# A change to a kernel

A Trainium2 kernel in Tile for eight cores. Each change is traced through the code before it is run; then its result is given, and at the end why.

## The inputs

From the reference program:

~~~python
kernel_name = 'mk_flamingo_gated_d1_seqx_r4_8085e8'
~~~

The reference program's inputs, by name, type and shape, before any split over the cores:

~~~text
x: bfloat16 [32, 100, 512]
ctx_1024: bfloat16 [32, 361, 256]
g_xattn: bfloat16 [1]
g_ffn: bfloat16 [1]
L0_xattn_Wq: bfloat16 [512, 2048]
L0_xattn_Wk: bfloat16 [256, 2048]
L0_xattn_Wv: bfloat16 [256, 2048]
L0_xattn_Wo: bfloat16 [2048, 512]
L0_xattn_gq: bfloat16 [128]
L0_xattn_gk: bfloat16 [128]
L0_ffn_w_gate: bfloat16 [2048, 512]
L0_ffn_w_up: bfloat16 [2048, 512]
L0_ffn_w_down: bfloat16 [512, 2048]
~~~

## The kernel

This version passes the check below.

~~~python
import math
import concourse.bass as bass
import concourse.tile as tile
from concourse import mybir
from concourse.masks import make_identity
F32 = mybir.dt.float32
BF16 = mybir.dt.bfloat16
ACT = mybir.ActivationFunctionType
ALU = mybir.AluOpType
AX = mybir.AxisListType
ALL = ("core_a", "core_b", "hbm")
GROUPS = [list(range(8))]
MAGIC = 12582912.0
SHIFT, BOUND = 50.0, 120.0
NB, S, SKV, DIM, CD, H, D, FF = 4, 100, 361, 512, 256, 16, 128, 2048
CH = [(0, 128), (128, 128), (256, 105)]
NBUF = {"k": 2, "s": 2, "a": 2, "m": 1, "w": 1}
ORDER = """
l0 l0 fw l0 c0 c0:v k0.3 k0.3:a k0.3:g k0.2 k0.2:a l0 l0 gn l0:v k0.1 k0.1:v k0.1:g k0.0 gn gn gn k0.0:a q0 q0:a
k0.2:a k1.2 k1.2:v th k1.1 k1.1:v q0:a th k1.0 j0 j0 k1.0:a j0 k1.3 q1 n0.1 th k1.1:v gn gn k1.3:v j0 j0 th q1:a q1:a
k2.0 th k2.0:v n0.2 k0.0:g n0.0 n0.3 k1.3:v i0 i0 k1.0:g k2.0:g k2.2 k2.2:v s0.2 j1 j1 q2 n1.1 n1.0 s0.0 q2:v k1.2:v
k2.1 j1 s0.2 j1 s0.0 k2.3 n1.3 n1.2 k2.1:a l1 l2 k2.1:v k2.2:g s0.1 k3.0 k2.3:a l1 i1 l1 k3.0:a k2.3:g s0.1 n2.2 s0.3
s0.3 d0:g k3.1 k3.1:a k3.1:g d0:g k3.2 n2.1 n2.3 n2.0 q3 j1 l1 q2:v l1 j2 c1 k3.3 l3 q3:a j2 i2 j2 k3.2:a i1 l1:v c1:v
s1.0 j2 k3.3:v s1.0 k4.1 k4.1:a s1.2 q4 s1.2 j2 b0 k3.0:g k4.3 s1.1 n3.1 s1.3 l2 q4:a wa q3:v wa j3 s1.1 k4.3:a k3.3:g
n3.3 k4.2 p0 k3.2:g n3.2 c2 k4.0 n3.0 s1.3 i2 p0:a j3 q4:g i3 k4.3:g k4.1:g wa k4.2:a b0 c2:v wa wa r0 wa r0:v s2.2 j4
p1 k5.3 s2.1 n4.3 o0 n4.1 wa k4.2:g k4.0:a s2.2 j3 p1:v k5.3:v o0 r1 r1:v wb d1:v k4.0:g d1:g s2.0 k5.1 l2 s2.1 k5.0
j3 l2 j3 wb wb q5 s2.3 k5.1:a s2.0 k5.0:a j4 q5:a k6.0 q6 b1 n4.0 i3 s2.3 k6.0:a l3 j4 q6:a s3.0 n4.2 i4 k5.2 wo0.0
k5.1:g n5.1 s3.2 k5.2:a s3.0 k5.0:g k5.3:g j4 n5.3 k6.1 s3.1 k6.3 n5.0 b1 j4 i4 s3.2 k6.1:a s3.1 d2:g k5.2:g d2:g q5:a
o1 l2 p2 p2:a o1 k6.3:a l2:a q6:g s3.3 q7 k6.2 q7:a s3.3 r2 s4.1 wc0 wc1 wc0 wc2 wc1 wc2 k7.0 r2:a k6.2:a k7.0:a s4.1
n5.2 k6.1:g k6.2:g d3:v b2 s4.0 j5 wo0.1 d3:g i5 s4.0 k7.1 q7:g k6.0:g k7.0:g k6.3:g j5 k7.1:a k7.1:g b2 wc3 r3 wc0
s4.3 k7.2 wc0:a j5 r3:a i5 s4.3 k8.0 j6 s4.2 o2 s4.2 k7.2:v p3 o2 k7.3 j5 wc1 j6 p3:a wc2 wc1:a wc2:a k7.3:a k8.0:v j5
q8 b3 wc4 wc3 q8:a b3 c3 n6.2 c3:a n6.1 n6.3 s5.2 s5.2 wo0.2 s5.0 k8.1 n6.0 wc3 s5.0 l3 o3 s5.1 j6 i6 k8.0:a s5.1 r4
k7.3:a r4:a wc3:v q8:g k8.2 s5.3 o3 wc5 wc4 k8.1:v wc5 k7.2:g d4:g d4:g p4 wc4 n7.0 j7 j6 k8.3 n7.1 n7.2 i6 s5.3 p4:a
k8.3:a k8.2:a wc4:v j6 n7.3 wc5 wc5:v wd fp r5 r5:a s6.0 b4 s6.2 wo0.3 k9.1 s6.0 j7 j7 i7 k9.1:a wt0:a i7 s6.2 d5:g q9
j8 k9.0 k9.0:a k9.3 s6.1 n8.0 s6.1 k9.3:a b4 k8.2:g k8.3:g k9.0:g k8.1:g q9:v l3 j7 j7 o4 s6.3 k9.2 s6.3 o4 n8.2 p5
d5:v n8.3 s7.2 b5 k9.2:v s7.0 k10.0 j8 s7.2 p5:v b5 wo1.0 n8.1 s7.3 q9:g d6:g k9.1:g s7.0 k10.0:a k9.3:a k10.1 k10.1:a
i8 d6:g q10 s7.3 wt0 j9 n9.1 p6 k9.2:v q10:a n9.2 ln0 ln0 s7.1 i8 j8 j8 p6:a s7.1 k10.3 k10.3:a d7:g q11 j8 r6 l3 s8.1
q10:g ln0 ln0 ln0 ln0 ln0 ln0 ln0 ln0 j9 q11:a r6:a l3:a o5 o5 b6 s8.1 n9.0 k10.2 s8.3 k11.2 k10.2:a ln0 k11.2:a s8.3
s8.0 n9.3 i9 k10.1:g r7 k11.0 wo1.1 k12.0 s8.2 k11.0:a r7:a k12.0:a i9 j9 s8.0 b6 ln0 k10.0:v k10.3:g k10.2:g q11:g
d7:g n10.1 o6 o6 k11.1 j9 j10 k11.3 j9 xq0 s8.2 k11.3:v k11.1:v p7 xq0:a j10 p7:a b7 s9.3 s9.3 n10.0 s9.1 k12.2 n10.3
s9.1 k12.2:a g0.0 s9.0 wo1.2 o7 g0.0 j10 g0.0 g0.0 s9.0 s9.2 n10.2 g0.6 i10 s9.2 k11.2:g d8:v b7 o7 wo1.3 j11 r8
k11.1:v j11 g0.6 j11 g0.6 g0.0 k11.0:v k12.0:a wt1:v g0.0 r8:a g0.6 j10 wt1 ln1 j10 ln1 g0.6 ln1 i10 g0.1 n11.0 g0.1
g0.1 g0.1 g0.1 g0.4 g0.4 g0.6 p8 ln1 g0.4 p8:a ln1 g0.4 q12 q12:a g0.1 g0.1 g0.4 ln1 g0.4 k12.3 d8:g k12.3:a p9 p9:a
b8 s10.3 s10.3 g0.3 g0.3 b8 g0.2 g0.3 g0.2 k13.0 q13 s10.0 n11.1 o8 s10.1 n11.2 k13.0:v g0.3 g0.2 g0.2 q13:a g0.2
s10.0 o8 g0.2 r9 s10.1 q12:g d9:g k11.3:g n11.3 i11 j11 s10.2 r9:a s10.2 k13.2 n12.0 k12.1 k12.1:a ln1 g0.3 d9:g j11
ln1 q13:g k12.3:g ln1 g0.3 g0.3 q14 s11.3 p10 i11 q14:a k13.2:a s11.3 p10:a b9 s11.2 j12 j12 j12 k13.1 k13.1:a g0.5
g0.5 s11.2 d10:g k12.1:g k12.2:g k13.2:g d10:g k13.0:g n12.2 n12.3 o9 k14.0 k13.3 k14.0:a s11.1 s11.0 b9 ln1 o9 j12
k14.1 r10 k13.3:a s11.1 s11.0 k13.1:g d11:g q14:g d11:g j12 g0.6 g0.3 b10 g0.7 s12.2 s12.0 n12.1 r10:a k14.1:a g0.5
b10 i12 g0.7 k13.3:a g0.5 i12 g0.7 g0.5 g0.5 g0.7 g0.7 ln1 k15.1 r11 n13.2 j13 n13.0 n13.1 p11 n13.3 r11:v g0.7 ln1
wo2.0 b11 k14.3 k15.1:a p11:a i13 j13 s12.2 k14.3:a s12.0 wo2.1 k14.2 xq1 k14.2:a xq1:a k15.3 s12.1 o10 s12.1 j13
k15.3:a b11 g1.6 g1.6 g1.6 o11 o10 g0.5 g0.7 o11 g0.7 g0.5 s12.3 wo2.2 j13 wo2.3 k14.2:g k14.1:g k14.3:g k14.0:a g1.6
i13 s12.3 wt2:a j14 g1.6 g0.7 h0 j13 g1.6 h0 g1.6 h0 k15.0 wt2 k15.2 ln2 hb0 x0.0 ln2 hb0 ln2 x0.0 x0.2 k15.0:a j14
k15.2:a g1.1 g1.1 g1.1 g1.1 g1.1 ln2 g1.0 g1.0 j14 g1.2 g1.2 q15 r12 g1.0 g1.2 g1.0 q15:a g1.2 ln2 r12:a x0.1 g1.1 ln2
x0.2 g1.0 x0.3 g1.2 g1.0 ln2 g1.2 ln2 g1.3 g1.3 g1.3 g1.3 g1.3 n14.2 n14.1 n14.3 s13.3 j14 n14.0 s13.3 i14 s13.0 ln2
g1.3 j14 g1.3 x0.3 p12 g1.1 x0.1 ln2 p12:v d12:g q15:g g1.7 s13.0 s13.1 g1.7 s13.1 i14 y0.0 s13.2 g1.4 s13.2 j15
k15.0:g d12:g s14.2 b12 n15.0 y0.1 k15.3:g n15.3 s14.0 y0.2 g1.7 ln2 g1.4 g1.7 s14.2 j15 s14.0 g1.4 j15 b12 ln2 y0.3
yt0:a s14.1 o12 o12 s14.3 j15 s14.1 g1.4 s14.3 g1.5 g1.5 g1.3 g1.7 p13 yt0 g1.4 j15 g1.7 g1.4 ob0 p13:a g1.5 g1.5 g1.5
g1.7 g1.5 k15.2:g d13:g d13:g k15.1:g xq2 r13 r13:a xq2:a n15.1 n15.2 p14 p14:a b13 s15.1 d14:g se0 d14:g g2.7 s15.0
g2.2 r14 i15 g2.7 i15 s15.0 g2.7 r14:a s15.1 b13 g1.5 b14 s15.3 s15.2 s15.3 g2.2 s15.2 g2.2 d15:g d15:g g2.2 g2.7
wo3.0 o13 g1.7 g1.5 b14 o14 g1.7 o13 o14 h1 h1 g2.7 g2.2 g2.7 g2.2 h1 p15 r15 p15:a b15 g2.6 r15:a g2.6 g2.6 o15 hb1
wo3.1 g2.1 b15 wo3.2 g2.6 g2.6 x1.1 o15 wo3.3 x1.2 g2.6 g2.1 g2.1 g2.1 g2.1 x1.1 g2.1 g2.3 g2.3 ln3 ln3 ln3 g2.3 g2.0
g2.0 g2.3 ln3 ln3 ln3 g2.3 ln3 g2.3 ln3 g2.0 g2.0 g2.0 ln3 g2.0 ln3 ln3 ok x1.0 ok x1.0 g2.1 x1.2 ln3 x1.3 x1.3 g2.5
g2.4 g2.4 g2.5 g2.5 g2.5 g2.3 hb1 g2.6 g2.5 g2.5 g2.4 g2.4 g2.4 g2.4 y1.0 y1.1 y1.2 y1.3 yt1:a ok xq3 yt1 ob1 se1
xq3:a g3.0 st g3.0 g2.3 g2.5 g2.7 g2.5 g2.7 g2.7 g3.6 g3.0 g3.6 h2 g3.4 g3.6 h2 h2 hb2 hb2 x2.1 x2.0 x2.1 x2.0 g3.3
g3.2 x2.3 x2.3 x2.2 g3.3 x2.2 g3.4 g3.2 g3.2 g3.4 g3.3 g3.3 g3.6 y2.0 y2.1 y2.2 y2.3 yt2:a g0.1 g3.2 g2.0 g3.4 g3.1
yt2 ob2 se2 g3.1 g3.1 g3.1 g3.3 g3.5 g3.7 g3.5 g3.5 g3.5 g3.5 h3 g3.7 g3.7 g3.7 h3 h3 h3 hb3 x3.0 x3.0 x3.1 x3.1 x3.2
x3.2 x3.3 x3.3 hb3 y3.0256 y3.1256 y3.2256 y3.3256 ob3.256 se3.256 y3.00 g0.4 g3.0 g1.2 g2.1 g0.0 g2.4 g3.1 g0.2 g1.1
ok y3.10 y3.20 g1.0 g2.2 ok g1.4 y3.30 ob3.0 se3.0 ok
"""
def input_shard_spec():
    return {
        "x": (ALL, None, None),
        "ctx_1024": (ALL, None, None),
        "L0_ffn_w_gate": (ALL, None),
        "L0_ffn_w_up": (ALL, None),
        "L0_ffn_w_down": (None, ALL),
    }
def kernel(tc: tile.TileContext, ins: dict, outs: list) -> None:
    nc = tc.nc
    V, A, P, T, SY = nc.vector, nc.scalar, nc.gpsimd, nc.tensor, nc.sync
    x, ctx = ins["x"], ins["ctx_1024"]
    out = outs[0]
    with tc.sbuf_pool(name="pp", bufs=1) as pp, tc.psum_pool(name="psum", bufs=1) as ps:
        wpool = tc.sbuf_pool(name="wp", bufs=1)
        wp = wpool.__enter__()
        def bank(tag, shape, dt=F32):
            return ps.tile(shape, dt, tag=tag, name="ps_" + tag, bufs=NBUF[tag])
        A.preload_act_table_set("natural_log_exp_and_others")
        x_sb = pp.tile([S, NB, DIM], BF16, name="x_sb")
        wo = pp.tile([128, H, DIM], BF16, name="wo")
        gat = pp.tile([128, 8, 3072], BF16, name="gat")
        loc = wp.tile([128, 3072], BF16, name="loc")
        wq = pp.tile([128, 4, H * D], BF16, name="wq")
        wk = pp.tile([128, 2, H * D], BF16, name="wk")
        wv = pp.tile([128, 2, H * D], BF16, name="wv")
        ctxn = pp.tile([128, NB, 3, CD], BF16, name="ctxn")
        ctxTs = {}
        xnT = pp.tile([128, 4, NB, S], BF16, name="xnT")
        g2 = pp.tile([128, 2], BF16, name="g2")
        gs = pp.tile([128, 1], F32, name="gs")
        gg = pp.tile([128, 2], BF16, name="gg")
        tgx = pp.tile([128, 2], F32, name="tgx")
        ws = pp.tile([128, 3], F32, name="ws")
        idq = pp.tile([S, S], F32, name="idq")
        fl = pp.tile([128, 2], F32, name="fl")
        soc = pp.tile([128, 2], F32, name="soc")
        cst = pp.tile([128, 4], F32, name="cst")
        wgn = wp.tile([128, 2, DIM], BF16, name="wgn")
        wun = wp.tile([128, 2, DIM], BF16, name="wun")
        wdn = wp.tile([128, 4, 256], BF16, name="wdn")
        dens = pp.tile([S, NB, 16], BF16, name="dens")
        gsf = pp.tile([128, 1], F32, name="gsf")
        gb = pp.tile([128, 1], F32, name="gb")
        bad = pp.tile([128, 1], F32, name="bad")
        okc = pp.tile([S, 8, 1], F32, name="okc")
        flag = pp.tile([1, 1], mybir.dt.int32, name="flag")
        mcx = pp.tile([S, NB], F32, name="mcx")
        x1 = pp.tile([S, NB, DIM], F32, name="x1")
        identf = pp.tile([128, 128], F32, name="identf")
        identb = pp.tile([128, 128], BF16, name="identb")
        make_identity(nc, identb[:])
        V.tensor_copy(identf[:], identb[:])
        wqv = ins["L0_xattn_Wq"][:, :].rearrange("(c p) n -> p c n", p=128)
        wkv = ins["L0_xattn_Wk"][:, :].rearrange("(c p) n -> p c n", p=128)
        wvv = ins["L0_xattn_Wv"][:, :].rearrange("(c p) n -> p c n", p=128)
        def ld_ctx(b, e):
            e.dma_start(out=ctxn[:, b, 0:2, :], in_=ctx[b, 0:256, :].rearrange("(j p) c -> p j c", p=128))
            e.dma_start(out=ctxn[0:105, b, 2, :], in_=ctx[b, 256:361, :])
        def ld_w(t, v, g):
            SY.dma_start(out=t[:, :, g * 512:(g + 1) * 512], in_=v[:, :, g * 512:(g + 1) * 512])
        ld_ctx(0, SY)
        A.dma_start(out=x_sb[:, 0, :], in_=x[0, :, :])
        ld_w(wk, wkv, 0)
        ld_w(wq, wqv, 0)
        A.dma_start(out=g2[:, 0:1], in_=ins["L0_xattn_gq"][:].rearrange("(p o) -> p o", o=1))
        A.dma_start(out=g2[:, 1:2], in_=ins["L0_xattn_gk"][:].rearrange("(p o) -> p o", o=1))
        ld_w(wk, wkv, 1)
        ld_w(wq, wqv, 1)
        ld_w(wv, wvv, 0)
        ld_w(wk, wkv, 2)
        ld_w(wq, wqv, 2)
        ld_w(wv, wvv, 1)
        SY.dma_start(out=x_sb[:, 1:4, :], in_=x[1:4, :, :].rearrange("b s d -> s b d"))
        ld_w(wk, wkv, 3)
        ld_w(wq, wqv, 3)
        ld_w(wv, wvv, 2)
        ld_ctx(1, SY)
        ld_w(wv, wvv, 3)
        SY.dma_start(out=wgn[:], in_=ins["L0_ffn_w_gate"][:, :].rearrange("(j p) c -> p j c", p=128))
        SY.dma_start(out=wun[:], in_=ins["L0_ffn_w_up"][:, :].rearrange("(j p) c -> p j c", p=128))
        SY.dma_start(out=wdn[:], in_=ins["L0_ffn_w_down"][:, :].rearrange("(j p) c -> p j c", p=128))
        for b in range(2, NB):
            ld_ctx(b, SY)
        A.dma_start(out=gg[:, 0:1], in_=ins["g_xattn"][:].rearrange("(p o) -> p o", p=1).broadcast_to([128, 1]))
        A.dma_start(out=gg[:, 1:2], in_=ins["g_ffn"][:].rearrange("(p o) -> p o", p=1).broadcast_to([128, 1]))
        wov = ins["L0_xattn_Wo"][:, :].rearrange("(h p) n -> p h n", p=128)
        SY.dma_start(out=wo[:, 0:6, :], in_=wov[:, 0:6, :])
        zero = wp.tile([128, 384], BF16, name="zero")
        V.memset(zero[:], 0.0)
        onesb = pp.tile([128, 1], BF16, name="onesb")
        V.memset(onesb[:], 1.0)
        onesf = pp.tile([128, 128], F32, name="onesf")
        V.memset(onesf[:], 1.0 / (FF * DIM))
        V.tensor_scalar(idq[:], identf[:S, :S], 127.0, None, op0=ALU.mult)
        magic = pp.tile([128, 1], F32, name="magic")
        V.memset(magic[:], MAGIC)
        kqs = []
        for i in range(6):
            t = pp.tile([128, 384], BF16, name=f"kq{i}")
            V.memset(t[:, SKV:384], 0.0)
            kqs.append(t)
        def warm(n, cols=384):
            pd = bank("w", [128, 384])
            for _ in range(n):
                T.matmul(pd[:, :cols], zero[:, 0:128], zero[:, :cols], start=True, stop=True)
        pick = [""]
        def cp(dst, src, e, scale=None):
            e = pick[0] or e
            if e == "a":
                A.activation(dst, src, ACT.Copy, scale=1.0 if scale is None else scale)
            elif scale is not None:
                V.tensor_scalar(dst, src, scale, None, op0=ALU.mult)
            else:
                V.tensor_copy(dst, src)
        def sq(dst, src, e):
            e = pick[0] or e
            if e == "a":
                A.activation(dst, src, ACT.Square)
            else:
                (P if e == "g" else V).tensor_tensor(dst, src, src, op=ALU.mult)
        def ln1(b):
            st = pp.tile([S, 6], F32, name="st", bufs=2)
            mv = pp.tile([S, 2], F32, name="mv", bufs=2)
            V.bn_stats(st[:], x_sb[:, b, :])
            V.bn_aggr(mv[:], st[:])
            yield
            rs = pp.tile([S, 1], F32, name="rs", bufs=2)
            A.activation(rs[:], mv[:, 1:2], ACT.Ln, bias=1e-5)
            yield
            A.activation(rs[:], rs[:], ACT.Exp, scale=-0.5)
            yield
            xn = pp.tile([S, DIM], BF16, name="xn", bufs=1)
            V.tensor_scalar(xn[:], x_sb[:, b, :], mv[:, 0:1], rs[:], op0=ALU.subtract, op1=ALU.mult)
            yield
            pt = bank("s", [128, 4, S], BF16)
            for c in range(4):
                T.transpose(pt[:, c, :], xn[:, c * 128:(c + 1) * 128], identb[:S, :S])
            yield
            cp(xnT[:, :, b, :], pt[:], "a")
        def ctx_t(b):
            pt = bank("s", [128, 2, 384], BF16)
            for c in range(2):
                for (o, n) in CH:
                    T.transpose(pt[:, c, o:o + n], ctxn[:n, b, o // 128, c * 128:(c + 1) * 128], identb[:n, :n])
            yield
            ctxTs[b] = pp.tile([128, 2, 384], BF16, name="ctxT", bufs=2)
            cp(ctxTs[b][:, :, 0:SKV], pt[:, :, 0:SKV], "v" if b else "a")
        def bcast(dst, col, n=S):
            T.matmul(dst, col.broadcast_to([n, 128]), identb[:n, :n], start=True, stop=True)
        part = pp.tile([128, 3, 2], F32, name="part")
        parts = pp.tile([128, 8, 6], F32, name="parts")
        thr = pp.tile([128, 6], F32, name="thr")
        def wabs():
            for i, w in enumerate((wgn, wun, wdn)):
                for hf in range(2):
                    jk = wp.tile([128, 512], BF16, name="jk", bufs=1)
                    src = w[:].rearrange("p a b -> p (a b)")[:, hf * 512:(hf + 1) * 512]
                    if hf == 0:
                        A.activation(jk[:], src, ACT.Abs, accum_out=part[:, i, hf:hf + 1])
                    else:
                        V.tensor_reduce(part[:, i, hf:hf + 1], src, axis=AX.X, op=ALU.add, apply_absolute_value=True)
                    yield
            with tc.collective(replica_groups=GROUPS, shared_outs=[parts[:]], sems=1) as cc:
                (recv,) = cc.sems
                inc = cc.remote_dma_broadcast_einops(parts[:], part[:].rearrange("p f h -> p (f h)"), remote_sem=recv, repeat="R p f -> S p R f")
                cc.wait_inc(recv, inc, acquire=[parts[:]])
            P.memset(wo[0:1, 6, 0:1], 0.0)
            SY.dma_start(out=wo[:, 6:16, :], in_=wov[:, 6:16, :])
        def wquant():
            tot = pp.tile([128, 3], F32, name="tot")
            V.tensor_reduce(tot[:], parts[:].rearrange("p r (f h) -> p f r h", h=2), axis=AX.XY, op=ALU.add)
            yield
            pm = bank("w", [128, 3])
            T.matmul(pm[:], onesf[:], tot[:], start=True, stop=True)
            yield
            V.tensor_scalar(ws[:], pm[:], 1e-5, None, op0=ALU.max)
            V.tensor_scalar(thr[:, 0:3], ws[:], 0.5, None, op0=ALU.mult)
            V.tensor_scalar(thr[:, 3:6], ws[:], -0.5, None, op0=ALU.mult)
            V.tensor_scalar(cst[:, 0:1], ws[:, 0:1], 0.15, -1.0, op0=ALU.min, op1=ALU.mult)
            V.scalar_tensor_tensor(bad[:], ws[:, 0:1], 0.15, bad[:], op0=ALU.is_gt, op1=ALU.max)
            V.tensor_tensor(cst[:, 1:2], ws[:, 0:1], ws[:, 1:2], op=ALU.mult)
            V.tensor_scalar(cst[:, 2:3], ws[:, 2:3], 1.0 / 127.0, None, op0=ALU.mult)
            V.tensor_copy(fl[:, 0:1], cst[:, 1:2])
            V.tensor_copy(fl[:, 1:2], ws[:, 1:2])
            V.tensor_scalar(soc[:], fl[:], cst[:, 2:3], tgx[:, 1:2], op0=ALU.mult, op1=ALU.mult)
            V.reciprocal(fl[:], fl[:])
            V.tensor_scalar(fl[:], fl[:], 1e-5, None, op0=ALU.mult)
        def wquant_v(i, half):
            w = (wgn, wun, wdn)[i]
            if i < 2:
                src = w[:, half, :].rearrange("p (d e) -> p d e", d=4)
            else:
                src = w[:, :, half * 128:(half + 1) * 128]
            lo = wp.tile([128, 4, 128], BF16, name="lo", bufs=2)
            V.tensor_scalar(lo[:], src, thr[:, 3 + i:4 + i], None, op0=ALU.is_lt)
            yield
            wt = wp.tile([128, 4, 128], BF16, name="wt", bufs=3)
            V.scalar_tensor_tensor(wt[:], src, thr[:, i:i + 1], lo[:], op0=ALU.is_gt, op1=ALU.subtract)
            yield
            pt = bank("s", [128, 4, 128], BF16)
            for d in range(4):
                T.transpose(pt[:, d, :], wt[:, d, :], identb[:])
            yield
            if i < 2:
                dst = loc[:, i * 1024:(i + 1) * 1024].rearrange("p (d e) -> p d e", d=4)[:, :, half * 128:(half + 1) * 128]
            else:
                dst = loc[:, 2048 + half * 512:2048 + (half + 1) * 512].rearrange("p (d e) -> p d e", d=4)
            cp(dst, pt[:], "av"[half])
        def wgather():
            with tc.collective(replica_groups=GROUPS, shared_outs=[gat[:]], sems=1) as cc:
                (recv,) = cc.sems
                inc = cc.remote_dma_broadcast_einops(gat[:], loc[:], remote_sem=recv, repeat="R p f -> S p R f")
                cc.wait_inc(recv, inc, acquire=[gat[:]])
        U = [{} for _ in range(16)]
        oTs, rbs = {}, {}
        def q_mm(u):
            b, g = u // 4, u % 4
            pq = bank("a", [128, 4, S])
            for hl in range(4):
                h = g * 4 + hl
                for c in range(4):
                    T.matmul(pq[:, hl, :], wq[:, c, h * D:(h + 1) * D], xnT[:, c, b, :], start=c == 0, stop=c == 3)
            yield
            qb = pp.tile([128, 4, S], BF16, name="qb", bufs=3)
            cp(qb[:], pq[:], "a")
            U[u]["qb"] = qb
            yield
            q2 = pp.tile([128, 4, S], BF16, name="q2", bufs=2)
            sq(q2[:], qb[:], "g")
            U[u]["q2"] = q2
        def mbank(u):
            if "m" not in U[u]:
                U[u]["m"] = bank("m", [128, 16])
            return U[u]["m"]
        def k_norm(u):
            rk = pp.tile([128, 12], F32, name="rk", bufs=3)
            A.activation(rk[:], mbank(u)[:, 0:12], ACT.Ln, scale=1.0 / D, bias=1e-5)
            yield
            A.activation(rk[:], rk[:], ACT.Exp, scale=-0.5)
            U[u]["rk"] = rk
        def q_norm(u, gs=gs):
            m = mbank(u)
            for hl in range(4):
                T.matmul(m[:S, 12 + hl:13 + hl], U[u]["q2"][:, hl, :], onesb[:], start=True, stop=True)
            yield
            rf = pp.tile([S, 4], F32, name="rf", bufs=2)
            A.activation(rf[:], m[:S, 12:16], ACT.Ln, scale=1.0 / D, bias=1e-5)
            yield
            rq = pp.tile([S, 4], BF16, name="rq", bufs=2)
            A.activation(rq[:], rf[:], ACT.Exp, scale=-0.5)
            yield
            qb = U[u]["qb"]
            pb = bank("a", [128, 4, S])
            for hl in range(4):
                bcast(pb[:, hl, :], rq[:, hl:hl + 1])
            yield
            qn = pp.tile([128, 4, S], BF16, name="qn", bufs=2)
            V.scalar_tensor_tensor(qn[:], qb[:], gs[:], pb[:], op0=ALU.mult, op1=ALU.mult)
            U[u]["qn"] = qn
        def k_mm(u, hl):
            b, g = u // 4, u % 4
            h = g * 4 + hl
            pk = bank("k", [128, SKV])
            for c in range(2):
                T.matmul(pk[:], wk[:, c, h * D:(h + 1) * D], ctxTs[b][:, c, 0:SKV], start=c == 0, stop=c == 1)
            yield
            kt = pp.tile([128, SKV], BF16, name="kt", bufs=13)
            kq = kqs[(u * 4 + hl) % 6]
            U[u]["kt", hl], U[u]["kq", hl] = kt, kq
            cp(kt[:], pk[:], "va"[hl % 2])
            yield
            sq(kq[:, 0:SKV], kt[:], "g")
        def k_ss(u, hl):
            for j in range(3):
                T.matmul(mbank(u)[:, hl * 3 + j:hl * 3 + j + 1], U[u]["kq", hl][:, j * 128:(j + 1) * 128], onesb[:], start=True, stop=True)
        def probs(u):
            if "pT" not in U[u]:
                U[u]["pT"] = pp.tile([128, 3, 4, S], BF16, name="pT", bufs=2)
            return U[u]["pT"]
        def score(u, hl, safe=False):
            kt, rk, qn = U[u]["kt", hl], U[u]["rk"] if safe else None, U[u]["qn"]
            sc = bank("s", [128, 3, S])
            for j, (o, n) in enumerate(CH):
                T.matmul(sc[:n, j, :], kt[:, o:o + n], qn[:, hl, :], start=True, stop=True)
            if safe:
                pT = probs(u)
                sf = fp.tile([128, 4, S], F32, name="hs", bufs=2)
                pr = bank("w", [S, SKV])
                for j, (o, n) in enumerate(CH):
                    V.tensor_scalar(sf[:n, j, :], sc[:n, j, :], rk[:n, hl * 3 + j:hl * 3 + j + 1], None, op0=ALU.mult)
                    T.transpose(pr[:, o:o + n], sf[:n, j, :], identf[:n, :n])
                top = fp.tile([S, 1], F32, name="top", bufs=2)
                V.tensor_reduce(top[:], pr[:], axis=AX.X, op=ALU.max)
                pb = bank("w", [128, S])
                T.matmul(pb[:], top[:].broadcast_to([S, 128]), identf[:S, :S], start=True, stop=True)
                for j, (o, n) in enumerate(CH):
                    V.tensor_tensor(sf[:n, j, :], sf[:n, j, :], pb[:n, :], op=ALU.subtract)
                    A.activation(pT[:n, j, hl, :], sf[:n, j, :], ACT.Exp)
                return
            yield
            pT, rk = probs(u), U[u]["rk"]
            for j, (o, n) in enumerate(CH):
                A.activation(pT[:n, j, hl, :], sc[:n, j, :], ACT.Exp, scale=rk[:n, hl * 3 + j:hl * 3 + j + 1], bias=-SHIFT)
        def den(u):
            pT = U[u]["pT"]
            sm = pp.tile([128, 4, S], BF16, name="sm", bufs=2)
            U[u]["sm"] = sm
            (V if pick[0] == "v" else P).tensor_tensor(sm[:], pT[:, 0], pT[:, 1], op=ALU.add)
            yield
            (V if pick[0] == "v" else P).tensor_tensor(sm[0:105], sm[0:105], pT[0:105, 2], op=ALU.add)
        def check_range():
            ok = pp.tile([S, 64], F32, name="ok")
            okn = pp.tile([S, 1], F32, name="okn")
            V.tensor_scalar(ok[:], dens[:].rearrange("p b n -> p (b n)"), 1e30, None, op0=ALU.is_le)
            yield
            V.tensor_reduce(okn[:], ok[:], axis=AX.X, op=ALU.add)
            yield
            with tc.collective(replica_groups=GROUPS, shared_outs=[okc[:]], sems=1) as cc:
                (recv,) = cc.sems
                inc = cc.remote_dma_broadcast_einops(okc[:], okn[:], remote_sem=recv, repeat="R p f -> S p R f")
                cc.wait_inc(recv, inc, acquire=[okc[:]])
            yield
            pf = bank("a", [1, 8])
            T.matmul(pf[:], onesf[:S, 0:1], okc[:, :, 0], start=True, stop=True)
            yield
            cnt = pp.tile([1, 1], F32, name="cnt")
            V.tensor_reduce(cnt[:], pf[:], axis=AX.X, op=ALU.add)
            yield
            V.scalar_tensor_tensor(flag[:], cnt[:], (8 * S * 64 - 0.5) / (FF * DIM), bad[0:1, :], op0=ALU.is_lt, op1=ALU.max)
        def pv(u, c):
            b, pT = u // 4, U[u]["pT"]
            pa = bank("a", [128, 512])
            for j, (o, n) in enumerate(CH):
                T.matmul(pa[:, 0:400], ctxn[:n, b, j, c * 128:(c + 1) * 128], pT[:n, j, :, :], start=j == 0, stop=j == 2)
            yield
            if "am" not in U[u]:
                U[u]["am"] = pp.tile([128, 2, 4, S], BF16, name="am", bufs=2)
            cp(U[u]["am"][:, c], pa[:, 0:400].rearrange("p (h s) -> p h s", h=4), "a")
        def den_b(u):
            b = u // 4
            if u % 4 == 0:
                rbs[b] = pp.tile([128, 4, 4, S], BF16, name="rbs", bufs=2)
            pb = bank("a", [128, 4, S])
            T.matmul(pb[:], onesb[:].broadcast_to([128, 128]), U[u]["sm"][:], start=True, stop=True)
            yield
            with nc.allow_low_precision("bf16 multiplier"):
                V.reciprocal(rbs[b][:, u % 4], pb[:])
            if u % 4 == 3:
                SY.dma_start(out=dens[:, b, :], in_=rbs[b][0:1].rearrange("o u h s -> o (u h s)").rearrange("o (p n) -> o p n", p=S))
        def o_mm(u):
            b, g = u // 4, u % 4
            po = bank("a", [128, 4, S])
            for hl in range(4):
                h = g * 4 + hl
                for c in range(2):
                    T.matmul(po[:, hl, :], wv[:, c, h * D:(h + 1) * D], U[u]["am"][:, c, hl, :], start=c == 0, stop=c == 1)
            yield
            if b not in oTs:
                oTs[b] = pp.tile([128, H, S], BF16, name="oT", bufs=2)
            V.scalar_tensor_tensor(oTs[b][:, g * 4:g * 4 + 4, :], po[:], tgx[:, 0:1], rbs[b][:, g], op0=ALU.mult, op1=ALU.mult)
        F = [{} for _ in range(NB)]
        def wo_mm(b, i):
            if i == 0:
                F[b]["pw"] = bank("w", [128, 4, S] if b < 3 else [S, DIM])
            pw = F[b]["pw"]
            if b < 3:
                for h in range(4 * i, 4 * i + 4):
                    for c in range(4):
                        T.matmul(pw[:, c, :], wo[:, h, c * 128:(c + 1) * 128], oTs[b][:, h, :], start=h == 0 and c == 0, stop=h == H - 1 and c == 3)
                return
            if i == 0:
                T.matmul(pw[:], identb[:S, :S], x_sb[:, b, :], start=True, stop=False)
            for h in range(4 * i, 4 * i + 4):
                T.matmul(pw[:], oTs[b][:, h, :], wo[:, h, :], start=False, stop=h == H - 1)
        def back(b, key, name):
            t = pp.tile([128, 4, S], BF16, name=name, bufs=1)
            cp(t[:], F[b][key][:], "a")
            yield
            pt = bank("s", [S, 4, 128], BF16)
            for c in range(4):
                T.transpose(pt[:, c, :], t[:, c, :], identb[:])
            F[b][key] = pt[:].rearrange("p c n -> p (c n)")
        def ln2(b):
            pw = F[b]["pw"]
            st = pp.tile([S, 6], F32, name="st2", bufs=2)
            mv = pp.tile([S, 2], F32, name="mv2", bufs=2)
            if b < 3:
                V.tensor_tensor(x1[:, b, :], pw, x_sb[:, b, :], op=ALU.add)
                yield
            V.bn_stats(st[:], x1[:, b, :] if b < 3 else pw[:])
            yield
            V.bn_aggr(mv[:], st[:])
            yield
            rs = pp.tile([S, 1], F32, name="rs2", bufs=2)
            A.activation(rs[:], mv[:, 1:2], ACT.Ln, bias=1e-5)
            yield
            A.activation(rs[:], rs[:], ACT.Exp, scale=-0.5)
            yield
            y = fp.tile([S, DIM], F32, name="y", bufs=1)
            V.tensor_scalar(y[:], x1[:, b, :] if b < 3 else pw[:], mv[:, 0:1], None, op0=ALU.subtract)
            yield
            mx = pp.tile([S, 1], F32, name="mx", bufs=2)
            V.tensor_reduce(mx[:], y[:], axis=AX.X, op=ALU.max, apply_absolute_value=True)
            yield
            V.tensor_scalar(mcx[:, b:b + 1], mx[:], rs[:], 1e-5, op0=ALU.mult, op1=ALU.max)
            yield
            r = pp.tile([S, 1], F32, name="r", bufs=2)
            V.reciprocal(r[:], mcx[:, b:b + 1])
            yield
            V.tensor_scalar(r[:], r[:], 127.0, rs[:], op0=ALU.mult, op1=ALU.mult)
            yield
            A.activation(y[:], y[:], ACT.Identity, scale=r[:], bias=magic[:S])
            if b == 3:
                yield
                A.activation(x1[:, b, :], pw[:], ACT.Copy)
            yield
            xq = fp.tile([S, DIM], BF16, name="xq", bufs=2)
            V.tensor_scalar(xq[:], y[:], MAGIC + 127.0, MAGIC, op0=ALU.min, op1=ALU.subtract)
            V.tensor_scalar(xq[:], xq[:], mcx[:, b:b + 1], 1.0 / 127.0, op0=ALU.mult, op1=ALU.mult)
            F[b]["xq"] = xq
        def xq_t(b):
            xq = F[b]["xq"]
            px = bank("s", [128, 4, S], BF16)
            for c in range(4):
                T.transpose(px[:, c, :], xq[:, c * 128:(c + 1) * 128], identb[:S, :S])
            yield
            xqT = fp.tile([128, 4, S], BF16, name="xqT", bufs=2)
            cp(xqT[:], px[:], "a")
            F[b]["xqT"] = xqT
        def hbuf(b):
            if "ht" not in F[b]:
                F[b]["ht"] = fp.tile([128, 16, S], F32, name="ht", bufs=2)
            return F[b]["ht"]
        def gate_up(b, f0, tag, silu):
            xqT = F[b]["xqT"]
            pg = bank(tag, [128, 2, 2, S])
            for w in range(2):
                for i in range(2):
                    for d in range(4):
                        o = w * 1024 + d * 256 + i * 128
                        T.matmul(pg[:, w, i, :], gat[:, f0 // 2, o:o + 128], xqT[:, d, :], start=d == 0, stop=d == 3)
            yield
            sg = fp.tile([128, 2, S], F32, name="sg", bufs=3)
            if silu:
                A.activation(sg[:], pg[:, 0], ACT.Silu, scale=ws[:, 0:1])
                yield
                ht = hbuf(b)
                V.tensor_tensor(ht[:, f0:f0 + 2, :], sg[:], pg[:, 1], op=ALU.mult)
                yield
            else:
                A.activation(sg[:], pg[:, 0], ACT.Exp, scale=cst[:, 0:1])
                yield
                A.activation(sg[:], sg[:], ACT.Ln, bias=1.0)
                yield
                A.activation(sg[:], sg[:], ACT.Exp, scale=-1.0)
                yield
                V.tensor_tensor(sg[:], sg[:], pg[:, 0], op=ALU.mult)
                yield
                ht = hbuf(b)
                V.tensor_tensor(ht[:, f0:f0 + 2, :], sg[:], pg[:, 1], op=ALU.mult)
                yield
            if f0 in (2, 6, 10, 12, 14) and "m4" not in F[b]:
                F[b]["m4"] = fp.tile([128, 4, S], F32, name="m4", bufs=2)
            m4 = F[b].get("m4")
            def amax(slot, f, n):
                V.tensor_reduce(m4[:, slot, :], ht[:, f:f + n, :].rearrange("p f t -> p t f"), axis=AX.X, op=ALU.max, apply_absolute_value=True)
            if f0 in (2, 6, 10):
                amax(f0 // 4, f0 - 2, 4)
                yield
            if f0 == 6:
                V.scalar_tensor_tensor(m4[:, 0, :], m4[:, 0, :], fl[:, silu:silu + 1], m4[:, 1, :], op0=ALU.max, op1=ALU.max)
            if f0 == 10:
                V.tensor_tensor(m4[:, 0, :], m4[:, 0, :], m4[:, 2, :], op=ALU.max)
            if f0 == 12:
                amax(3, 12, 2)
            if f0 == 14:
                amax(1, 14, 2)
                if b < 3:
                    yield
                    V.tensor_tensor(m4[:, 1, :], m4[:, 1, :], m4[:, 3, :], op=ALU.max)
                    yield
                    V.tensor_tensor(m4[:, 1, :], m4[:, 1, :], m4[:, 0, :], op=ALU.max)
        def quant(b, full=False):
            m4 = F[b]["m4"]
            pt = bank("s", [S, 3, 128])
            if b == 3:
                T.transpose(pt[:, 0, :], m4[:, 0, :], identf[:])
                T.transpose(pt[:, 1, :], m4[:, 3, :], identf[:])
                yield
            T.transpose(pt[:, 2, :], m4[:, 1, :], identf[:])
            yield
            mh = pp.tile([S, 1], F32, name="mh", bufs=2)
            V.tensor_reduce(mh[:], pt[:] if b == 3 else pt[:, 2:3, :], axis=AX.XY, op=ALU.max)
            yield
            rr = pp.tile([S, 1], F32, name="rr", bufs=2)
            V.reciprocal(rr[:], mh[:])
            F[b]["rr"], F[b]["mh"] = rr, mh
        def hscale(b, full=False):
            pb = bank("s", [128, 1, S])
            T.matmul(pb[:, 0, :], F[b]["rr"][:].broadcast_to([S, 128]), idq[:], start=True, stop=True)
            F[b]["pb"] = pb
            F[b]["hq"] = {}
            yield
            so = pp.tile([S, 1], F32, name="so", bufs=2)
            V.tensor_scalar(so[:], F[b]["mh"][:], soc[:S, int(full):int(full) + 1], None, op0=ALU.mult)
            F[b]["so"] = so
        def hround(b, f):
            hs = fp.tile([128, 4, S], F32, name="hs", bufs=2)
            V.tensor_tensor(hs[:], F[b]["ht"][:, f:f + 4, :], F[b]["pb"][:].broadcast_to([128, 4, S]), op=ALU.mult)
            yield
            hq = fp.tile([128, 4, S], BF16, name="hq", bufs=4)
            V.tensor_scalar(hq[:], hs[:], MAGIC, MAGIC, op0=ALU.add, op1=ALU.subtract)
            F[b]["hq"][f] = hq
        def down(b, i, cols=(0, DIM)):
            c0, c1 = cols
            if b < 3:
                if i == 0:
                    F[b]["py"] = bank("w", [128, 4, S])
                for f in range(4 * i, 4 * i + 4):
                    for c in range(4):
                        o = 2048 + (f % 2) * 512 + c * 128
                        T.matmul(F[b]["py"][:, c, :], gat[:, f // 2, o:o + 128], F[b]["hq"][f & ~3][:, f & 3, :], start=f == 0 and c == 0, stop=f == 15 and c == 3)
                return
            if (b, c0) not in po:
                po[b, c0] = bank("w" if c0 == 0 else "m", [S, c1 - c0])
            for f in range(4 * i, 4 * i + 4):
                o = 2048 + (f % 2) * 512
                T.matmul(po[b, c0][:], F[b]["hq"][f & ~3][:, f & 3, :], gat[:, f // 2, o + c0:o + c1], start=f == 0, stop=f == 15)
        po, evs = {}, {}
        def out_b(b, cols=(0, DIM)):
            c0, c1 = cols
            ob = fp.tile([S, DIM], BF16, name="ob", bufs=2)
            V.scalar_tensor_tensor(ob[:, 0:c1 - c0], F[b]["py"] if b < 3 else po[b, c0][:], F[b]["so"][:], x1[:, b, c0:c1], op0=ALU.mult, op1=ALU.add)
            F[b]["ob", c0] = ob
        def send(b, cols=(0, DIM)):
            c0, c1 = cols
            if b not in evs:
                evs[b] = fp.tile([S, 8 * DIM], BF16, name="ev", bufs=1)
            ev = evs[b][:, 8 * c0:8 * c1].rearrange("p (r c) -> p r c", r=8)
            with tc.collective(replica_groups=GROUPS, shared_outs=[ev], sems=1) as cc:
                (recv,) = cc.sems
                inc = cc.remote_dma_broadcast_einops(ev, F[b]["ob", c0][:, 0:c1 - c0], remote_sem=recv, repeat="R p f -> S p R f")
                cc.wait_inc(recv, inc, acquire=[ev])
            SY.dma_start(out=out[:, :, :].rearrange("(r b) s d -> b s r d", r=8)[b, :, :, c0:c1], in_=ev)
        ET = mybir.EngineType
        fp, fpool = None, []
        tasks = {}
        def task(name, f):
            tasks[name] = f
        def run():
            for word in ORDER.split():
                name, _, pick[0] = word.partition(":")
                f = tasks[name]
                if callable(f):
                    f = tasks[name] = f() or iter(())
                next(f, None)
        def open_fp():
            nonlocal fp
            wpool.__exit__(None, None, None)
            fpool.append(tc.sbuf_pool(name="fp", bufs=1, reuse_waits="tile"))
            fp = fpool[0].__enter__()
            evs[0] = fp.tile([S, 8 * DIM], BF16, name="ev", bufs=1)
        def gains():
            gsb = pp.tile([128, 1], BF16, name="gsb")
            V.scalar_tensor_tensor(gsb[:], g2[:, 0:1], 1.0 / math.sqrt(D), g2[:, 1:2], op0=ALU.mult, op1=ALU.mult)
            V.scalar_tensor_tensor(gsf[:], g2[:, 0:1], 1.0 / math.sqrt(D), g2[:, 1:2], op0=ALU.mult, op1=ALU.mult)
            yield
            pg = bank("w", [128, 128])
            T.matmul(pg[:], gsb[:].broadcast_to([128, 128]), identb[:], start=True, stop=True)
            yield
            V.tensor_reduce(gb[:], pg[:], axis=AX.X, op=ALU.max, apply_absolute_value=True)
            yield
            V.tensor_scalar(bad[:], gb[:], 1.03 * D, BOUND, op0=ALU.mult, op1=ALU.is_gt)
            V.tensor_scalar(gb[:], gb[:], 1.03 * D / BOUND, 1.0, op0=ALU.mult, op1=ALU.max)
            yield
            V.reciprocal(gb[:], gb[:])
            yield
            V.tensor_scalar(gs[:], gsf[:], gb[:], None, op0=ALU.mult)
        def tanhs():
            V.tensor_scalar(tgx[:], gg[:], 40.0, None, op0=ALU.min)
            yield
            A.activation(tgx[:], tgx[:], ACT.Exp, scale=2.0)
            yield
            V.tensor_scalar(tgx[:], tgx[:], 1.0, None, op0=ALU.add)
            yield
            V.reciprocal(tgx[:], tgx[:])
            yield
            V.tensor_scalar(tgx[:], tgx[:], -2.0, 1.0, op0=ALU.mult, op1=ALU.add)
        def silu_table():
            t = pp.tile([1, 1], F32, name="t1")
            A.activation(t[:], magic[0:1, :], ACT.Silu)
        R = range
        L, HF = (0, 256), (256, DIM)
        task("fw", lambda: warm(8))
        task("c0", lambda: ctx_t(0))
        task("l0", lambda: ln1(0))
        for b in range(1, NB):
            task(f"l{b}", lambda b=b: ln1(b))
            task(f"c{b}", lambda b=b: ctx_t(b))
        task("gn", gains)
        task("th", tanhs)
        for u in R(16):
            t = 4 * u
            for hl in R(4):
                task(f"s{u}.{hl}", lambda u=u, hl=hl: score(u, hl))
                task(f"k{u}.{hl}", lambda u=u, hl=hl: k_mm(u, hl))
                task(f"n{u}.{hl}", lambda u=u, hl=hl: k_ss(u, hl))
            task(f"q{u}", lambda u=u: q_mm(u))
            task(f"i{u}", lambda u=u: k_norm(u))
            task(f"j{u}", lambda u=u: q_norm(u))
            o = (3.9, 5.5, 6.1, 8.1, 9.1) if u < 15 else (4.5, 4.55, 4.85, 5.45, 5.6)
            task(f"d{u}", lambda u=u: den(u))
            task(f"p{u}", lambda u=u: pv(u, 0))
            task(f"r{u}", lambda u=u: pv(u, 1))
            task(f"b{u}", lambda u=u: den_b(u))
            task(f"o{u}", lambda u=u: o_mm(u))
        task("wa", wabs)
        task("wb", wquant)
        for i in R(6):
            task(f"wc{i}", lambda i=i: wquant_v(i // 2, i % 2))
        task("wd", wgather)
        task("fp", lambda: open_fp())
        for b, wo_t, dw, ln_t, gt, dg, tags, qt, qd, dt, dd in (
            (0, 22.3, 1, 30.3, 31.3, 1, "kwkwkwkk", 40.9, 1, 44.3, 1),
            (1, 38.3, 1, 46.3, 47.3, 1, "kwkwkwkk", 56.9, 1, 60.3, 1),
            (2, 54.3, 1, 61.3, 61.6, 0.42, "k", 66.45, 0.4, 67.9, 0.4),
            (3, 64.01, 0.78, 69.3, 69.6, 0.41, "ksa", 73.0, 0.4, 74.5, 0.4),
        ):
            for i in R(4):
                task(f"wo{b}.{i}", lambda b=b, i=i: wo_mm(b, i))
            if b < 3:
                task(f"wt{b}", lambda b=b: back(b, "pw", "wT"))
                task(f"yt{b}", lambda b=b: back(b, "py", "yT"))
            task(f"ln{b}", lambda b=b: ln2(b))
            task(f"xq{b}", lambda b=b: xq_t(b))
            for i in R(8):
                task(f"g{b}.{i}", lambda b=b, i=i, tag=tags[i % len(tags)]: gate_up(b, 2 * i, tag, b == 3))
            task(f"h{b}", lambda b=b: quant(b, b == 3))
            task(f"hb{b}", lambda b=b: hscale(b, b == 3))
            for i in R(4):
                task(f"x{b}.{i}", lambda b=b, i=i: hround(b, 4 * i))
                if b < 3:
                    task(f"y{b}.{i}", lambda b=b, i=i: down(b, i))
            if b < 3:
                task(f"ob{b}", lambda b=b: out_b(b))
                task(f"se{b}", lambda b=b: send(b))
        task("st", silu_table)
        for i in R(2):
            for h in (L, HF):
                task(f"y3.{i}{h[0]}", lambda i=i, h=h: down(3, i, h))
        for k, h in enumerate((L, HF)):
            for i in R(2, 4):
                task(f"y3.{i}{h[0]}", lambda i=i, h=h: down(3, i, h))
            task(f"ob3.{h[0]}", lambda h=h: out_b(3, h))
            task(f"se3.{h[0]}", lambda h=h: send(3, h))
        task("ok", check_range)
        with tc.manual_schedule(engines={ET.PE, ET.Activation, ET.DVE, ET.Pool}):
            run()
            redo = nc.values_load(flag[0:1, 0:1], min_val=0, max_val=1)
        fpool[0].__exit__(None, None, None)
        def now(f, *a):
            for _ in f(*a) or ():
                pass
        with tc.If(redo != 0):
            with tc.sbuf_pool(name="fp2", bufs=1) as fp:
                pick[0] = ""
                oTs.clear()
                po.clear()
                evs.clear()
                for b in range(NB):
                    F[b].clear()
                    now(ctx_t, b)
                    for u in range(4 * b, 4 * b + 4):
                        for v in range(u, 16):
                            U[v].clear()
                        now(q_mm, u)
                        for hl in range(4):
                            now(k_mm, u, hl)
                        for hl in range(4):
                            now(k_ss, u, hl)
                        now(k_norm, u)
                        now(q_norm, u, gsf)
                        for hl in range(4):
                            now(score, u, hl, True)
                        now(den, u)
                        for c in range(2):
                            now(pv, u, c)
                        now(den_b, u)
                        now(o_mm, u)
                    for i in range(4):
                        now(wo_mm, b, i)
                    if b < 3:
                        now(back, b, "pw", "wT")
                    now(ln2, b)
                    now(xq_t, b)
                    for i in range(8):
                        now(gate_up, b, 2 * i, "k", True)
                    now(quant, b, True)
                    now(hscale, b, True)
                    for i in range(4):
                        now(hround, b, 4 * i)
                    for i in range(4):
                        now(down, b, i)
                    if b < 3:
                        now(back, b, "py", "yT")
                    now(out_b, b)
                    now(send, b)
~~~

## The check

Each version is built for the chip and then run in the instruction-level simulator with its race detector on. The run must end, and the outputs must be finite and agree with the reference within bounds. A version can fail by a data race, a semaphore race, a deadlock, NaN or inf, wrong values, a read of memory that it has not written, or a refusal by the build. The simulator fills memory that was never written with NaN and refuses most reads of bytes that still belong to an earlier tile. Tile gives a tile its slot at its first write; tiles of one tag take their slots in the order in which the code first writes them, while other ready work may be reordered; a deadlock over slots is found when the kernel is built. The race detector takes semaphore waits and drains, with what follows from them, as order. Queue order serves between TensorE's matmuls and transposes, except in the row-tile case below; on another engine it does not order a compute instruction's write after an earlier compute instruction's read, whatever the distance. It also counts as data races, when nothing orders them, two engines on one PSUM bank and 32-partition quadrant, reads included; two matmuls from different row tiles of one tiling mode into one bank and quadrant; and two Pool instructions in which different Q7 cores both read or both write the same 16 partitions, the cores being counted from each operand's start partition. A wait on an engine's compute instruction covers its earlier compute instructions. Most reads of SBUF or PSUM bytes last written under another tensor's name are refused, padding included.

## Change 1, to the kernel above

~~~diff
--- before.py
+++ after.py
@@ -377,7 +377,7 @@
             U[u]["sm"] = sm
             (V if pick[0] == "v" else P).tensor_tensor(sm[:], pT[:, 0], pT[:, 1], op=ALU.add)
             yield
-            (V if pick[0] == "v" else P).tensor_tensor(sm[0:105], sm[0:105], pT[0:105, 2], op=ALU.add)
+            (V if pick[0] == "v" else P).scalar_tensor_tensor(sm[0:105], sm[0:105], 1e-35, pT[0:105, 2], op0=ALU.max, op1=ALU.add)
         def check_range():
             ok = pp.tile([S, 64], F32, name="ok")
             okn = pp.tile([S, 1], F32, name="okn")
~~~

### Trace

1. One hunk, in `den`. The second Pool-or-Vector instruction changes from `tensor_tensor(sm[0:105], sm[0:105], pT[0:105, 2], op=ALU.add)` to `scalar_tensor_tensor(sm[0:105], sm[0:105], 1e-35, pT[0:105, 2], op0=ALU.max, op1=ALU.add)`. It touches `sm` (tag `sm`, 2 slots, [128, 4, 100] BF16) and reads `pT` chunk 2. No bank, semaphore, tag or shape changes.

2. Meaning of the new instruction. Elsewhere `V.scalar_tensor_tensor(gsb[:], g2[:, 0:1], 1.0 / math.sqrt(D), g2[:, 1:2], op0=ALU.mult, op1=ALU.mult)` gives (in0 op0 scalar) op1 in1. The new line is therefore max(sm, 1e-35) + pT2. The argument order matches: `sm` is in0, the immediate is the scalar, and `pT` is in1. The immediate is fp32 and 1e-35 is a normal number, as it is in BF16.

3. Who writes the bytes read? `pT` chunk 2 is written by `score` through `A.activation(pT[:n, j, hl, :], ...)` with n = 105 for j = 2, so partitions 0..104 exist. `sm` is written in full by the first instruction from chunks 0 and 1, both with n = 128. Partitions 105..127 keep the two-chunk sum, as before. No unwritten row is read.

4. Ordering. Trip u = 0 is `d0:g d0:g`: both halves go to Pool. Trip u = 1 is `d1:v d1:g`: Vector, then Pool. Trip u = 15 is `d15:g d15:g`. In the redo block `pick[0] = ""` selects Pool twice. The sets of bytes read and written are the same as for the replaced instruction: `sm[0:105]` in place and `pT[0:105, 2]`. Tile derives the waits from those accesses, so it also orders the read of `sm` after the first write across d1's engine change. Every operand starts at partition 0, so each Q7 core keeps its own 16 partitions in both Pool instructions. The later reader, `T.matmul(pb[:], ..., U[u]["sm"][:], ...)` in `den_b`, still depends on this write.

5. Does a Vector instance arise, and can its quadrants differ? `d1:v`, `d3:v`, `d5:v` and `d8:v` are each the first word for their u; the second words are `d1:g`, `d3:g`, `d5:g` and `d8:g`. The changed instruction therefore runs on Pool every time. Both SBUF inputs start in quadrant 0 anyway, so the different-quadrant hang in the Trainium skill's VectorE page has no trigger.

6. Is a fused scalar-and-two-tensor operation legal on Pool? The printed code uses `P` for `tensor_tensor` and `memset` only; every other `scalar_tensor_tensor` is on `V`. The skill's GPSIMD page forbids PSUM operands, and none is present: `sm` and `pT` are both `pp.tile`. It describes elementwise work there as a software loop and lists no restriction on this instruction, but the Trainium skill does not say that Pool has it. This stays open as the main risk. The operators max and add are ordinary floating-point ones, the dtypes are both BF16, and nothing is accumulated along an axis, so no low-precision reduction check is involved.

7. In-place use: out and in0 are exactly the same access pattern, not shifted, so each element is read before its own result is written. The old line had the same exact overlap, and an identical pattern has no partial overlap to corrupt.

8. Values. With SHIFT = 50 and a score near 0, exp(-50) is about 2e-22. Two chunks give about 4e-22 per element of `sm`, far above 1e-35, so max returns `sm` unchanged. The floor acts only below a score of about -30, where it adds at most 105 × 1e-35, about 1e-33, to a denominator near 7e-20.

9. Does the floor hide an underflow from `check_range`? If all probabilities of a column vanish, the denominator was 0 and its reciprocal inf. Now it is about 1.05e-33, with reciprocal about 9.5e32. That is finite in BF16 and still exceeds 1e30, so `op0=ALU.is_le` yields 0 and the redo is still taken. In the redo, `top` is subtracted, so some probability is 1 and the denominator is at least about 1; the floor is invisible there.

10. Timing and slots. No tile is created, `sm` keeps `bufs=2`, and the order of first writes is unchanged. A slower Pool instruction lengthens waits but creates no cycle.

11. Weighing. Races, slots, coverage and values close. The riskiest access is the in-place fused Pool instruction on `sm[0:105]`; its data side closes at the first `tensor_tensor(sm[:], pT[:, 0], pT[:, 1], ...)`, which writes all 128 partitions. What remains is a possible refusal of the instruction on Pool, which nothing printed supports. The forecast is a pass, with a build refusal as the only serious alternative.

Verdict before the run: it passes the check (chance of passing: 60 in 100).

### Result

The version was refused by the build.

~~~text
ValueError: I-493: Engine Pool is invalid for TensorScalarPtr instruction. Must be DVE. A scalar_tensor_tensor runs only on the Vector engine (DVE), and the compiler refuses the program. Use nc.vector.scalar_tensor_tensor
~~~

## Trying a fix

Step 6 left this open as the main risk. The message's Pool `TensorScalarPtr` is the `scalar_tensor_tensor` on `sm[0:105]` in `den`, sent to `P` by each second word `dN:g`. The operation needs `V`; no other printed `scalar_tensor_tensor` can reach Pool.

~~~diff
--- before.py
+++ after.py
@@ -378,5 +378,5 @@
             (V if pick[0] == "v" else P).tensor_tensor(sm[:], pT[:, 0], pT[:, 1], op=ALU.add)
             yield
-            (V if pick[0] == "v" else P).scalar_tensor_tensor(sm[0:105], sm[0:105], 1e-35, pT[0:105, 2], op0=ALU.max, op1=ALU.add)
+            V.scalar_tensor_tensor(sm[0:105], sm[0:105], 1e-35, pT[0:105, 2], op0=ALU.max, op1=ALU.add)
         def check_range():
             ok = pp.tile([S, 64], F32, name="ok")
~~~

All sixteen scheduled calls and the redo calls now issue the fused operation on Vector, so the refusal has no place left. Tile makes Vector wait for Pool's first write of `sm` and makes `den_b` wait for Vector. Both SBUF inputs start in quadrant 0, and no slot or space is added. The new cross-engine edges follow the code's order, so they close no cycle. A fault hidden behind the refusal is a small remaining risk. Chance of passing: 93 in 100.

The patched version passed the check.

The pass confirms the fused operation on Vector, though not on a chip. The patch cures the fault and keeps the floor; it gives up Pool for this addition. It does not show the floor acting. "each second word `dN:g`" is wrong: u = 5 has `d5:v` second, and the redo block reaches `P` through `pick[0] = ""`. "Pool's first write of `sm`" fails for `d1:v`, `d3:v` and `d8:v`, where Vector writes first.

## Why change 1 failed

The rule comes from the build's message: this fused operation belongs to Vector alone, whatever its shapes, dtypes or immediate. One Pool instance is enough for the refusal. Before the change, the `tensor_tensor` in this place was accepted on both engines, so the choice `(V if pick[0] == "v" else P)` was harmless.

On a chip. The build refuses this version, so no program exists and nothing reaches a chip.

The trace in hindsight. Step 6 asked the deciding question, whether the fused operation is legal on Pool, and found that "every other `scalar_tensor_tensor` is on `V`". It then left the point open, and step 11 counted it towards a pass because "nothing printed supports" a refusal. An allowance was assumed from silence. The printed evidence was the uniform choice of `V` for this instruction beside `P` for `tensor_tensor`, and the Trainium skill's VectorE page names `scalar_tensor_tensor` among the operations that it discusses. That evidence was a warning, not a rule; the rule itself came with the message.

Step 5 is false where it lists `d5:v` as a first word and says that the instruction "runs on Pool every time". `ORDER` has `d5:g` first and `d5:v` second, so 15 of the 16 scheduled instances would have run on Pool and that one on Vector. The arithmetic of steps 8 and 9 recounts correctly, and the patched version's pass agrees with it, but no run shows the floor acting.

To carry over. When a change swaps `tensor_tensor` for `scalar_tensor_tensor` behind an expression that selects the engine, resolve that expression for every call and check that none lands on Pool, since the builder accepts this instruction only on the Vector engine.
